# A change to a kernel

A Trainium2 kernel in raw Bass. Each change is traced through the code before it is run; then its result is given, and at the end why.

## The inputs

From the reference program:

~~~python
kernel_name = 'mk_vit_tower_cls_d4_tok_img1024_r4_e944b1'
~~~

The reference program's inputs, by name, type and shape:

~~~text
x: float32 [8, 256, 256, 1]
cls_tok: float32 [1, 1, 256]
L0_tok_Wa: float32 [1024, 1]
L0_tok_ba: float32 [1]
L0_tok_Wd1: float32 [3072, 3]
L0_tok_bd1: float32 [3]
L0_tok_Wd2: float32 [12288, 3]
L0_tok_bd2: float32 [3]
L0_tok_Wd3: float32 [49152, 3]
L0_tok_bd3: float32 [3]
L0_attn_Wk: float32 [64, 256]
L0_attn_Wv: float32 [64, 256]
L0_attn_Wq: float32 [64, 256]
L0_attn_Wg: float32 [1, 256]
L0_attn_bg: float32 [1]
L0_attn_Wo: float32 [256, 64]
L0_ffn_norm_scale: float32 [256]
L0_ffn_w_router: float32 [8, 256]
L0_ffn_w_up: float32 [8, 1024, 256]
L0_ffn_w_down: float32 [8, 256, 512]
L1_attn_Wq_down: float32 [256, 1024]
L1_attn_Wk_down: float32 [256, 1024]
L1_attn_Wv_down: float32 [256, 1024]
L1_attn_Wq_up_c: float32 [64, 8]
L1_attn_Wq_up_e: float32 [64, 8]
L1_attn_Wk_up_c: float32 [64, 8]
L1_attn_Wk_up_e: float32 [64, 8]
L1_attn_Wv_up: float32 [64, 16]
L1_attn_Wc: float32 [256, 256]
L1_ffn_w_router: float32 [16, 256]
L1_ffn_gate_up_proj: float32 [16, 256, 1024]
L1_ffn_down_proj: float32 [16, 512, 256]
L1_ffn_w_gate: float32 [512, 256]
L1_ffn_w_up: float32 [512, 256]
L1_ffn_w_down: float32 [256, 512]
L2_attn_Win_f: float32 [1024, 256]
L2_attn_convw_f: float32 [512, 4]
L2_attn_convb_f: float32 [512]
L2_attn_Wx_f: float32 [80, 512]
L2_attn_Wdt_f: float32 [512, 16]
L2_attn_bdt_f: float32 [512]
L2_attn_Alog_f: float32 [512, 32]
L2_attn_Dp_f: float32 [512]
L2_attn_Wout_f: float32 [256, 512]
L2_attn_ln_g_f: float32 [256]
L2_attn_ln_b_f: float32 [256]
L2_attn_Win_b: float32 [1024, 256]
L2_attn_convw_b: float32 [512, 4]
L2_attn_convb_b: float32 [512]
L2_attn_Wx_b: float32 [80, 512]
L2_attn_Wdt_b: float32 [512, 16]
L2_attn_bdt_b: float32 [512]
L2_attn_Alog_b: float32 [512, 32]
L2_attn_Dp_b: float32 [512]
L2_attn_Wout_b: float32 [256, 512]
L2_attn_ln_g_b: float32 [256]
L2_attn_ln_b_b: float32 [256]
L2_attn_Wfuse: float32 [256, 512]
L2_attn_bfuse: float32 [256]
L2_ffn_gate_w: float32 [8, 256]
L2_ffn_down_w: float32 [8, 64, 256]
L2_ffn_down_b: float32 [8, 64]
L2_ffn_up_w: float32 [8, 256, 64]
L2_ffn_up_b: float32 [8, 256]
L3_attn_W_Q: float32 [256, 256]
L3_attn_W_K: float32 [256, 256]
L3_attn_W_V: float32 [256, 256]
L3_attn_W_K_prime: float32 [256, 256]
L3_attn_W_O: float32 [256, 256]
L3_attn_alpha: float32 []
L3_ffn_router_w: float32 [32, 256]
L3_ffn_router_b: float32 [32]
L3_ffn_weights1: float32 [32, 256, 64]
L3_ffn_bias1: float32 [32, 64]
L3_ffn_weights2: float32 [32, 64, 256]
L3_ffn_bias2: float32 [32, 256]
~~~

## The kernel

This version passes the check below. Parts that the changes do not touch are left out, as marked.

~~~python
from contextlib import ExitStack
import numpy as np
import concourse.bass as bass
from concourse import mybir
F32 = mybir.dt.float32
BF16 = mybir.dt.bfloat16
U32 = mybir.dt.uint32
ALU = mybir.AluOpType
ACT = mybir.ActivationFunctionType
AX = mybir.AxisListType.X
P = 128
B = 8
# ... lines 13 to 15 left out
T = IMG + 1
# ... lines 17 to 19 left out
class Turn:
    def __init__(self, i, per, credit=0):
        self.i, self.per, self.credit = i, per, credit
    def __call__(self, n):
        return self.i * self.per + (n + self.credit)
def signal(nc, ctx, name):
    return ctx.enter_context(nc.semaphore(name))
# ... lines 27 to 39 left out
def settle(eng, k):
    eng.sem_inc(k.passed, 1)
# ... lines 42 to 69 left out
def section_tokens(nc, k, img, wa, wd, tok_b):
    rows = [IMG >> l for l in range(4)]
    cols = [8 >> l for l in range(4)]
    BB = 2
    G = 32
    with ExitStack() as ctx:
        sb = lambda name, shape: ctx.enter_context(nc.sbuf_tensor("tok_" + name, shape, F32))
# ... lines 77 to 97 left out
        with nc.Block() as block:
# ... lines 99 to 122 left out
            def _(dve):
# ... lines 124 to 133 left out
                for l in (1, 2, 3):
                    R, N = cols[l], rows[l]
                    L, Hh = lo[:, :, 0:R, 0:2 * N], hi[:, :, 0:R, 0:2 * N]
                    nc.vector.tensor_tensor(L, src[:, :, 0::2, :], src[:, :, 1::2, :], ALU.add)
                    link(nc.vector.tensor_tensor(Hh, src[:, :, 0::2, :], src[:, :, 1::2, :], ALU.subtract))
                    for bb in range(BB):
# ... lines 140 to 144 left out
                        last = nc.vector.tensor_tensor(det[l][:, bb, 2], H0, H1, ALU.subtract)
# ... lines 146 to 181 left out
                for bb in range(BB):
                    nc.vector.tensor_scalar_mul(low[3][:, bb], low[3][:, bb], ex[:, 18 + bb:19 + bb])
                    for j, l in enumerate((3, 2, 1)):
                        for s in range(3):
                            at = j * 6 + bb * 3 + s
                            last = nc.vector.tensor_scalar_mul(det[l][:, bb, s], det[l][:, bb, s], ex[:, at:at + 1])
                link(last)
                for l in (3, 2, 1):
                    R, N = cols[l], rows[l]
                    for bb in range(BB):
# ... lines 192 to 196 left out
                        last = nc.vector.tensor_tensor(H1, det[l][:, bb, 1], det[l][:, bb, 2], ALU.subtract)
                    link(last)
                    dst = low[l - 1] if l > 1 else pix
                    for bb in range(BB):
                        L, Hh = lo[:, bb, 0:R, 0:2 * N], hi[:, bb, 0:R, 0:2 * N]
                        nc.vector.tensor_tensor(dst[:, bb, 0::2, :], L, Hh, ALU.add)
                        last = nc.vector.tensor_tensor(dst[:, bb, 1::2, :], L, Hh, ALU.subtract)
# ... lines 204 to 209 left out
def layer_norm(nc, k, block, after=None):
    sq, rstd, ps = [k.ln_sq, k.ln_cen], k.ln_rstd, k.ln_ps
# ... lines 212 to 271 left out
def section_memory(nc, k, wqv, wk, wg, bg, wo):
# ... lines 273 to 276 left out
    with ExitStack() as ctx:
        sb = lambda name, shape: ctx.enter_context(nc.sbuf_tensor("mem_" + name, shape, F32))
        ps = lambda name, shape: ctx.enter_context(nc.psum_tensor("mem_" + name, shape, F32))
# ... lines 280 to 289 left out
        p_s, p_r = ps("ps", [P, BANK]), ps("pr", [P, BANK])
# ... lines 291 to 295 left out
        with nc.Block() as block:
# ... lines 297 to 382 left out
            def _(act):
# ... lines 384 to 406 left out
                nc.scalar.activation(gate[:], p_z[0:B, 0:T], ACT.Exp, bias=nbg[0:B, :], scale=-1.0).then_inc(s["exp_gate"], 1)
# ... lines 408 to 419 left out
            def _(dve):
                link = Link(dve, k.dve_link)
                def columns(i):
                    dve.wait_ge(s["spread"], i + 1)
                    nc.vector.tensor_scalar(dec[:, i % 2, 0:T], p_c[:, 0:T], ccol[:, 0, i:i + 1], 0.0, ALU.subtract, ALU.min)
                    nc.vector.tensor_scalar(dec[:, i % 2, T:S3], p_c[:, P:T], ccol[:, 1, i:i + 1], 0.0, ALU.subtract, ALU.min).then_inc(s["cols"], 1)
# ... lines 426 to 438 left out
                dve.wait_ge(s["w_in"], 16 * 5)
# ... lines 440 to 461 left out
RING, NB, NE = 3, 6, 4
# ... lines 463 to 501 left out
def section_attention(nc, k, tag, causal, scale, con, w_q, w_k, w_v, w_o, fold=None, rope=None, w_k2=None, alpha=None):
# ... lines 503 to 506 left out
    with ExitStack() as ctx:
        sb = lambda name, shape, dt=F32: ctx.enter_context(nc.sbuf_tensor(tag + "_" + name, shape, dt))
        ps = lambda name, shape: ctx.enter_context(nc.psum_tensor(tag + "_" + name, shape, F32))
# ... lines 510 to 524 left out
        maskb, eyeb = sb("maskb", [P, 2, 3 * P], BF16), sb("eyeb", [P, P], BF16)
# ... lines 526 to 536 left out
        free = [signal(nc, ctx, tag + "_free%d" % n) for n in range(RING)]
# ... lines 538 to 541 left out
        def read_out(eng, *key):
            eng.wait_ge(free[order[key] % RING], order[key] // RING + 1)
        def bank(*key):
            return ring[:, order[key] % RING]
        def released(ins, *key):
            ins.then_inc(free[order[key] % RING], 1)
# ... lines 548 to 553 left out
        with nc.Block() as block:
            @block.sync
            def _(sp):
                ld = lambda dst, src: sp.dma_start(dst, src).then_inc(s["w_in"], 16)
# ... lines 558 to 576 left out
            def _(pool):
                def last_token(i):
                    pool.wait_ge(k.ln_free, i + 2)
                    if i >= 2:
                        read_out(pool, "v", i - 2)
                    nc.gpsimd.tensor_copy(xl[:, i % 2], k.x[:, :, i, T - 1:T].broadcast_to([P, C, HEADS])).then_inc(s["xl_in"], 1)
                def last_value(i):
# ... lines 584 to 586 left out
                    nc.gpsimd.tensor_tensor(vlb[:, i % 2, :, :, 0:DH], vr[:, i % 2].rearrange("p (g j d) -> p g j d", j=J4, d=DH),
                                            eye16.rearrange("p (g j) -> p g j", j=J4).unsqueeze(3).broadcast_to([HEADS, G, J4, DH]), ALU.mult).then_inc(s["vl_in"], 1)
                def last_columns(u):
# ... lines 590 to 596 left out
                    hs = slice(J4 * g, J4 * g + J4)
# ... lines 598 to 613 left out
            def _(pe):
                taken = [0]
                def take(*key):
# ... lines 617 to 619 left out
                    if n >= RING:
                        pe.wait_ge(free[n % RING], n // RING)
# ... lines 622 to 625 left out
                pe.wait_ge(s["w_in"], 16 * n_in)
# ... lines 627 to 639 left out
                def project(u):
                    i, g = u // G, u % G
                    cols = slice(g * P, g * P + P)
# ... lines 643 to 661 left out
                def scores(u, a, jp):
# ... lines 663 to 670 left out
                    b1, b2 = (u + 1) % NB, u % NB
# ... lines 672 to 758 left out
                def last_out(i):
# ... lines 760 to 808 left out
            def _(act):
# ... lines 810 to 834 left out
                def take_values(u, a):
# ... lines 836 to 839 left out
                    nc.scalar.copy(os_[:, u % 2, a, :], po[:, ua % 2, 0:256]).then_inc(s["os_in"], 1)
# ... lines 841 to 879 left out
            def _(dve):
# ... lines 881 to 890 left out
                dve.wait_ge(s["w_in"], 16 * n_in)
# ... lines 892 to 964 left out
                def last_query_max(i):
                    done(dve, "lq", i)
                    link(nc.vector.tensor_reduce(mlq[:], bank("lq", i)[0:HEADS, 0:A, 0:T], AX, ALU.max))
                    nc.vector.tensor_scalar(nlq[:, i % 2, :], mlq[:], -scale, None, ALU.mult).then_inc(s["nlq_in"], 1)
# ... lines 969 to 1016 left out
                    if 0 <= u + 1 < U:
                        lower_query(u + 1)
        clear(nc, k, [*s.values(), *free])
DI, NS_, RK, KC = 512, 32, 16, 4
DJ = DI // P
NQ_ = 8
QN = NS_ // NQ_
# ... lines 1024 to 1029 stand in the diff
        w_in, w_x = sb("win", [P, C, 2 * DI]), sb("wx", [P, DJ, 2 * NS_ + RK])
        w_dt = sb("wdt", [2 * NS_ + RK, DI])
        w_out, w_fu = sb("wout", [P, DJ, D]), sb("wfu", [P, C, D])
        cols = sb("cols", [P, 2, DJ, KC + 3])
        a_n = sb("an", [P, 2, DJ, NS_])
        lnc = sb("lnc", [P, 2, 3, C])
        eye3 = sb("eye3", [3 * NS_, NS_])
        sel = sb("sel", [3 * NS_, NS_, P], BF16)
        uc2, zs2, dt2, dtu2 = (sb(n, [P, 2, DJ, T]) for n in ("uc", "zs", "dt", "dtu"))
# ... lines 1039 to 1057 stand in the diff
        SUB = 4 * NCH
        def image(u, d):
            return u - B * d
        def units(eng, body):
            body(0, 0, 0, None, 0)
            with eng.Fori(0, B // 2 - 1) as m:
                body(2 * m + 1, 1, 0, 0, 0)
# ... lines 1065 to 1071 left out
        def per_unit(eng, sem, u, per):
            n = [0]
            def link(ins):
                n[0] += 1
                assert n[0] <= per
                ins.then_inc(sem, 1)
                eng.wait_ge(sem, u * per + n[0])
            return link
        with nc.Block() as block:
            @block.sync
            def _(sp):
# ... lines 1083 to 1086 left out
                for dst, src in first:
                    sp.dma_start(dst, src).then_inc(s["w_in"], 16)
                sp.wait_ge(s["proj_done"], 8 * B)
                sp.wait_ge(s["xd_done"], B)
                sp.wait_ge(s["dt_done"], DJ * B)
                for dst, src in ((w_in[:], b["win"]), (w_x[:], b["wx"]), (w_dt[2 * NS_:], b["wdt"])):
                    sp.dma_start(dst, src).then_inc(s["in_back"], 16)
                sp.wait_ge(s["o_done"], B)
                sp.wait_ge(s["f_done"], B)
                for dst, src in ((w_out[:], b["wout"]), (w_fu[:], b["wfu"])):
                    sp.dma_start(dst, src).then_inc(s["out_back"], 16)
            @block.gpsimd
            def _(pool):
                pool.wait_ge(k.ln_free, B + 1)
                pool.sem_inc(s["hc_done"], 4)
                def take(u, d):
                    dst = k.xb[:, :, 0:T] if d == 0 else k.xb[:, :, T - 1::-1]
                    nc.gpsimd.tensor_copy(dst, k.x[:, :, bass.ds(image(u, d), 1), :].rearrange("p c o t -> p c (o t)")).then_inc(s["x_in"], 1)
                def lead(v):
                    nc.gpsimd.memset(e2[:, :, 0:3], 0.0)
                    nc.gpsimd.memset(dt2[:, v, :, 0:2], 0.0)
                    nc.gpsimd.memset(dtu2[:, v, :, 0:1], 0.0).then_inc(s["lead"], 1)
                def taps(u, v, pair):
                    link = per_unit(pool, s["conv_link"], u * 2 + pair, KC - 1)
                    pool.wait_ge(s["proj_free"], Turn(u, 8, 2)(2 * pair + 2))
# ... lines 1112 to 1114 left out
                def cut(u, m):
                    pool.wait_ge(s["part_set"], 2 * u + m + 1)
                    r = slice(0, 2 * NS_)
                    nc.gpsimd.tensor_tensor(rank[r, :], rank[r, :], part[:, m, :], ALU.subtract).then_inc(s["part_cut"], 1)
                def soften(u, v, j):
                    link = per_unit(pool, s["soft_link"], u * DJ + j, 5)
                    if j == 0:
                        pool.wait_ge(s["dt_exp"], u + 1)
                    link(nc.gpsimd.tensor_tensor(e1[:, j, :], e1[:, j, :], dtu2[:, v, j, :], ALU.mult))
                    link(nc.gpsimd.tensor_tensor(e1[:, j, :], e1[:, j, :], e2[:, j, :], ALU.subtract))
                    settle(pool, k)
                    link(nc.gpsimd.tensor_scalar_max(e1[:, j, :], e1[:, j, :], 0.0))
# ... lines 1127 to 1132 stand in the diff
                        j, q = n // QN, n % QN
                        if j == 0:
                            pool.wait_ge(s["c_free"], c_free(NQ_ * (q + 1)))
                        for half in range(2):
                            part_ = slice(4 * half, 4 * half + 4)
                            pool.wait_ge(s["b_free"], scanned(4 * n + 2 * half + 2))
                            if half == 0:
# ... lines 1140 to 1150 stand in the diff
                            if n == 3:
                                pool.wait_ge(s["dt_set"], Turn(u, DJ)(DJ))
                                settle(pool, k)
                                lead(1 - v)
                            if n in (5, 6):
                                taps(u + 1, 1 - v, n - 5)
                            if n in (9, 10):
# ... lines 1158 to 1161 left out
                                soften(u + 1, 1 - v, 1)
                take(0, 0)
                lead(0)
                for pair in range(2):
                    taps(0, 0, pair)
                for m in range(2):
                    cut(0, m)
# ... lines 1169 to 1174 stand in the diff
                pe.wait_ge(s["sel_set"], 1)
                pe.wait_ge(s["w_in"], 16 * 13)
                def project(u, n):
                    pe.wait_ge(s["proj_free"], Turn(u, 8, 2)(n - 1))
                    for c in range(C):
                        ins = nc.tensor.matmul(pm[:, n % 2, 0:T], w_in[:, c, n * P:n * P + P], k.xb[:, c, 0:T], start=(c == 0), stop=(c == C - 1))
                    ins.then_inc(s["proj_done"], 1)
                def b_c_rank(u, v):
                    pe.wait_ge(s["proj_free"], Turn(u, 8, 2)(8))
                    pe.wait_ge(s["uc_done"], u + 1)
                    for j in range(DJ):
                        ins = nc.tensor.matmul(pm[0:2 * NS_ + RK, 0, 0:T], w_x[:, j, :], uc2[:, v, j, :], start=(j == 0), stop=(j == DJ - 1))
                    ins.then_inc(s["xd_done"], 1)
                def time_step(u, j):
                    if j == 0:
                        pe.wait_ge(s["xd_out"], u + 1)
                    r = slice(2 * NS_, 2 * NS_ + RK)
                    if j >= 2:
                        pe.wait_ge(s["dt_free"], Turn(u, DJ)(j if j == 3 else 1))
# ... lines 1194 to 1208 stand in the diff
                    if m % 2 == 0:
                        pe.wait_ge(s["hc_done"], Turn(u, 2 * NCH, 4)(2 * n + m // 2 + 1))
                    if m == 0 and q == 0:
# ... lines 1212 to 1223 stand in the diff
                    if m == 3:
                        ins.then_inc(s["o_done"], 1)
                def mean(u):
                    pe.wait_ge(s["o_out"], u + 1)
                    for c in range(C):
                        ins = nc.tensor.matmul(pm[:, 1, 0:T], k.mean[:], k.ln_sq[:, c, :], start=(c == 0), stop=(c == C - 1))
                    ins.then_inc(s["t_done"], 1)
                def variance(u):
                    pe.wait_ge(s["sqd"], u + 1)
                    for c in range(C):
                        ins = nc.tensor.matmul(pm[:, 1, 0:T], k.mean[:], k.ln_sq[:, c, :], start=(c == 0), stop=(c == C - 1))
                    ins.then_inc(s["var"], 1)
                def fuse(u, c):
                    pe.wait_ge(s["normed"], u + 1)
                    for cc in range(C):
                        ins = nc.tensor.matmul(pm[:, c, 0:T], w_fu[:, cc, c * P:c * P + P], k.ln_cen[:, cc, :], start=(cc == 0), stop=(cc == C - 1))
                    if c == 0:
                        ins.then_inc(s["f_done"], 1)
                def body(u, v, d, before, after):
# ... lines 1243 to 1249 stand in the diff
                                spread_b(u, v, 4 * n + m + 2)
                            elif after is not None:
                                spread_b(u + 1, 1 - v, 4 * n + m + 2 - SUB)
                            if n >= 2:
                                total(u, n - 2, m)
                            elif before is not None:
                                total(u - 1, NCH - 2 + n, m)
                            if n < QN:
                                spread_c(u, v, NQ_ * n + 2 * m)
                                spread_c(u, v, NQ_ * n + 2 * m + 1)
                            if after is not None:
                                if (n, m) == (4, 0):
                                    if (after, d) == (1, 0):
                                        pe.wait_ge(s["in_back"], 16 * 3)
                                    pe.wait_ge(s["x_in"], u + 2)
                                    pe.wait_ge(s["c_free"], Turn(u, NS_, 2)(NS_))
                                if n in (4, 5) and m in (0, 2):
                                    project(u + 1, 2 * (n - 4) + m // 2)
                                if (n, m) in ((7, 1), (7, 2)):
                                    if m == 1 and before is not None:
# ... lines 1270 to 1274 left out
                                    b_c_rank(u + 1, 1 - v)
                                if n == 10 and m < 2:
                                    if m == 1 and before is not None:
                                        pe.wait_ge(s["cent"], u)
                                    time_step(u + 1, m)
                                if (n, m) in ((11, 0), (12, 0)):
                                    time_step(u + 1, n - 9)
# ... lines 1282 to 1288 stand in the diff
                                        if after is not None:
                                            pe.wait_ge(s["proj_free"], Turn(u + 1, 8, 2)(DJ))
                                        else:
                                            pe.wait_ge(s["c_free"], Turn(u, NS_, 2)(NS_))
                                    outward(u - 1, 1 - v, m)
                                if (n, m) == (9, 1):
                                    mean(u - 1)
                                if (n, m) == (11, 1):
                                    if after is not None:
                                        pe.wait_ge(s["dt_free"], Turn(u + 1, DJ)(2))
# ... lines 1299 to 1301 left out
                                if (n, m) == (13, 0):
                                    if after is not None:
                                        pe.wait_ge(s["dt_free"], Turn(u + 1, DJ)(DJ))
                                    fuse(u - 1, 0)
                    if (before, d) == (0, 1):
                        pe.wait_ge(s["out_back"], 16 * 2)
                pe.wait_ge(s["x_in"], 1)
                for n in range(8):
                    project(0, n)
# ... lines 1311 to 1317 stand in the diff
                last = UN - 1
                for n in (NCH - 2, NCH - 1):
                    for m in range(4):
                        total(last, n, m)
                pe.wait_ge(s["f_out"], last + 2)
                for m in range(4):
                    outward(last, 1, m)
                mean(last)
                variance(last)
                fuse(last, 1)
                fuse(last, 0)
            @block.scalar
            def _(act):
                ln_scalar(act)
                link = Link(act, k.act_link)
                act.wait_ge(s["w_in"], 16 * 13)
                act.wait_ge(s["rates"], 1)
                link(nc.scalar.activation(a_n[:], a_n[:], ACT.Exp))
                link(nc.scalar.mul(a_n[:], a_n[:], -1.0))
                act.sem_inc(s["proj_free"], 2)
                act.sem_inc(s["c_free"], 2)
                def take_u(u, v, d, n):
                    if n == 0:
                        act.wait_ge(s["lead"], u + 1)
                    act.wait_ge(s["proj_done"], Turn(u, 8)(n + 1))
                    for m, dst in enumerate((e2[:, n, 3:T], dt2[:, v, n, 2:T], dtu2[:, v, n, 1:T])):
                        nc.scalar.activation(dst, pm[:, n % 2, 0:T - (KC - 1 - m)], ACT.Copy, scale=cols[:, d, n, m:m + 1])
                    nc.scalar.activation(e1[:, n, :], pm[:, n % 2, 0:T], ACT.Identity, bias=cols[:, d, n, KC:KC + 1], scale=cols[:, d, n, KC - 1:KC]).then_inc(s["proj_free"], 1)
                def take_z(u, v):
                    for n in range(DJ):
                        act.wait_ge(s["proj_done"], Turn(u, 8)(DJ + n + 1))
                        nc.scalar.activation(zs2[:, v, n, :], pm[:, n % 2, 0:T], ACT.Silu).then_inc(s["proj_free"], 1)
                    act.wait_ge(s["conv_link"], Turn(u, 2 * (KC - 1))(2 * (KC - 1)))
                    nc.scalar.activation(uc2[:, v], e1[:], ACT.Silu).then_inc(s["uc_done"], 1)
                    act.preload_act_table_set("natural_log_exp_and_others")
                def take_rank(u):
                    act.wait_ge(s["xd_done"], u + 1)
                    nc.scalar.copy(rank[:], pm[0:2 * NS_ + RK, 0, 0:T]).then_inc(s["xd_out"], 1)
                    act.wait_ge(s["xd_out"], u + 1)
                    nc.scalar.copy(part[:, 0, :], rank[0:2 * NS_, :]).then_inc(s["part_set"], 1)
                def second(u):
                    act.wait_ge(s["part_cut"], 2 * u + 1)
                    nc.scalar.copy(part[:, 1, :], rank[0:2 * NS_, :]).then_inc(s["part_set"], 1)
                def stack(u, v):
                    act.wait_ge(s["part_cut"], 2 * u + 2)
# ... lines 1363 to 1366 left out
                    ins.then_inc(s["stacked"], 1)
                def take_dt(u, v, d, j):
                    act.wait_ge(s["dt_done"], Turn(u, DJ)(j + 1))
                    src = pm[:, int(j == 1), 0:T]
                    nc.scalar.activation(dt2[:, v, j, :], src, ACT.Relu, bias=cols[:, d, j, KC + 1:KC + 2])
                    nc.scalar.activation(e1[:, j, :], src, ACT.Abs, bias=cols[:, d, j, KC + 1:KC + 2]).then_inc(s["dt_free"], 1)
                def soften(u, v):
                    hlink = per_unit(act, s["act_head"], u, 2)
                    act.wait_ge(s["dt_free"], Turn(u, DJ)(DJ))
# ... lines 1376 to 1379 left out
                def take_out(u):
                    act.wait_ge(s["o_done"], u + 1)
                    nc.scalar.copy(k.ln_sq[:], pm[:, :, 0:T]).then_inc(s["o_out"], 1)
                def square(u):
                    act.wait_ge(s["cent"], u + 1)
                    nc.scalar.activation(k.ln_sq[:], k.ln_cen[:], ACT.Square).then_inc(s["sqd"], 1)
                def root(u):
                    act.wait_ge(s["var"], u + 1)
                    per_unit(act, s["act_tail"], u, 1)(nc.scalar.activation(k.ln_rstd[:], pm[:, 1, 0:T], ACT.Ln, bias=k.eps[:, 0:1]))
                    nc.scalar.activation(pm[:, 1, 0:T], k.ln_rstd[:], ACT.Exp, scale=-0.5).then_inc(s["std"], 1)
                def affine(u, d):
                    act.wait_ge(s["scaled"], u + 1)
                    for c in range(C):
                        ins = nc.scalar.activation(k.ln_cen[:, c, :], k.ln_cen[:, c, :], ACT.Identity, bias=lnc[:, d, 1, c:c + 1], scale=lnc[:, d, 0, c:c + 1])
                    ins.then_inc(s["normed"], 1)
                def decay(u, v, d, n, m, free):
                    j, q = n // QN, n % QN
                    if q == 0 and m == 0:
                        act.wait_ge(s["dt_set"], Turn(u, DJ)(j + 1))
                    if free is not None:
# ... lines 1400 to 1417 stand in the diff
                            take_u(u + 1, 1 - v, after, 3)
                        if n == 7 and before is not None:
                            take_out(u - 1)
                        if n == 10 and before is not None:
                            square(u - 1)
                        if n == 11 and before is not None:
                            root(u - 1)
                        if n == 12 and before is not None:
                            affine(u - 1, before)
                        for m in range(4):
                            free = Turn(u, SUB, 4)(4 * (n - 1) + m + 1) if n or before is not None else None
                            if n + 1 < NCH:
                                decay(u, v, d, n + 1, m, free)
                            elif after is not None:
                                decay(u + 1, 1 - v, after, 0, m, free)
                            if n < QN:
# ... lines 1434 to 1445 stand in the diff
                            if n == 5:
                                take_u(u + 1, 1 - v, after, 1)
                                take_u(u + 1, 1 - v, after, 2)
                            if n == 7:
                                take_z(u + 1, 1 - v)
                            if n == 9:
                                take_rank(u + 1)
                            if n == 10:
                                take_dt(u + 1, 1 - v, after, 0)
                                take_dt(u + 1, 1 - v, after, 1)
                                second(u + 1)
                            if n == 11:
                                take_dt(u + 1, 1 - v, after, 2)
                            if n == 12:
                                take_dt(u + 1, 1 - v, after, 3)
                                soften(u + 1, 1 - v)
# ... lines 1462 to 1468 stand in the diff
                take_rank(0)
                for j in range(DJ):
                    take_dt(0, 0, 0, j)
# ... lines 1472 to 1483 stand in the diff
                affine(last, 1)
            @block.vector
            def _(dve):
# ... lines 1487 to 1492 stand in the diff
                nc.vector.tensor_copy(sel[:], eye3[:].unsqueeze(2).broadcast_to([3 * NS_, NS_, P])).then_inc(s["sel_set"], 1)
                dve.sem_inc(s["b_free"], 4)
                dve.sem_inc(s["y_free"], 2)
                dve.sem_inc(s["ys_done"], 2)
# ... lines 1497 to 1505 stand in the diff
                def scale(u):
                    dve.wait_ge(s["std"], u + 1)
                    nc.vector.tensor_tensor(k.ln_cen[:], k.ln_cen[:], pm[:, 1, 0:T].unsqueeze(1).broadcast_to([P, C, T]), ALU.mult).then_inc(s["scaled"], 1)
                def add(u, d):
                    dve.wait_ge(s["f_done"], u + 1)
                    for c in range(C):
                        hb = k.h[:, c, bass.ds(image(u, d), 1), :].rearrange("p o t -> p (o t)")
                        if d == 0:
                            ins = nc.vector.scalar_tensor_tensor(out=hb, in0=pm[:, c, 0:T], scalar=lnc[:, 0, 2, c:c + 1], in1=hb, op0=ALU.add, op1=ALU.add)
                        else:
                            ins = nc.vector.tensor_tensor(hb, hb, pm[:, c, T - 1::-1], ALU.add)
                    ins.then_inc(s["f_out"], 1)
                def product(u, v, p):
                    j = p // (4 * QN)
                    if p % (4 * QN) == 0:
# ... lines 1521 to 1527 stand in the diff
                        j = n // QN
                        for m in range(4):
                            p = 4 * n + m
                            if p + 1 < SUB:
                                product(u, v, p + 1)
                            elif after is not None:
# ... lines 1534 to 1552 stand in the diff
                                    scale(u - 1)
                                if (n, m) == (13, 2):
                                    add(u - 1, before)
                product(0, 0, 0)
# ... lines 1557 to 1562 stand in the diff
        clear(nc, k, s.values())
def section_adapters(nc, k, w_g, w_d, b_d, w_u, b_u):
    E, BN = 8, 64
    HC = E * BN // P
    with ExitStack() as ctx:
        sb = lambda name, shape, dt=F32: ctx.enter_context(nc.sbuf_tensor("ada_" + name, shape, dt))
        ps = lambda name, shape: ctx.enter_context(nc.psum_tensor("ada_" + name, shape, F32))
# ... lines 1570 to 1574 left out
        st = sb("st", [B, 4])
# ... lines 1576 to 1583 left out
        py = k.ln_ps
        s = {n: signal(nc, ctx, "ada_" + n) for n in "w_in pooled logits sm_in sm_out diag_set spread gates_set h_done h_act h_scaled y_done y_out".split()}
        ln_tensor, ln_scalar, ln_vector = layer_norm(nc, k, None)
        with nc.Block() as block:
            @block.sync
            def _(sp):
                for dst, src in ((wg[:], w_g), (wd[:], w_d), (wu[:], w_u), (bd[:], b_d), (bu[:], b_u), (iota[:], k.iota[0:E].partition_broadcast(P))):
                    sp.dma_start(dst, src).then_inc(s["w_in"], 16)
            @block.tensor
            def _(pe):
                def down(i, half):
                    if i:
                        pe.wait_ge(s["h_act"], 2 * i + half - 1)
# ... lines 1597 to 1610 left out
                pe.wait_ge(s["w_in"], 16 * 6)
# ... lines 1612 to 1625 left out
            def _(act):
                ln_scalar(act)
                act.wait_ge(s["sm_in"], 1)
                nc.scalar.activation(ex[:], lg[:], ACT.Exp).then_inc(s["sm_out"], 1)
                act.wait_ge(s["w_in"], 16 * 6)
# ... lines 1631 to 1640 left out
            def _(dve):
# ... lines 1642 to 1646 left out
                def scale(i):
# ... lines 1648 to 1660 left out
                nc.vector.tensor_scalar(lg[:], pl[0:B, 0:E], st[:, 0:1], None, ALU.subtract).then_inc(s["sm_in"], 1)
                dve.wait_ge(s["w_in"], 16 * 6)
# ... lines 1663 to 1677 left out
                nc.vector.tensor_tensor(diag[:], wt[:].unsqueeze(1).broadcast_to([B, B, E]), k.ident[0:B, 0:B].unsqueeze(2).broadcast_to([B, B, E]), ALU.mult).then_inc(s["diag_set"], 1)
# ... lines 1679 to 1695 left out
NCK = -(-NTOK // P)
# ... lines 1697 to 1699 left out
NCK = -(-NTOK // P)
def chunk_width(m):
    return min(P, NTOK - m * P)
def section_sparse(nc, k, tag, E, top, w_router, w_up, w_down, b_router=None, scale=None, shared=False):
# ... lines 1704 to 1712 left out
    with ExitStack() as ctx:
        sb = lambda name, shape, dt=F32: ctx.enter_context(nc.sbuf_tensor(tag + "_" + name, shape, dt))
        ps = lambda name, shape: ctx.enter_context(nc.psum_tensor(tag + "_" + name, shape, F32))
# ... lines 1716 to 1725 left out
        mx, st, gt = sb("mx", [P, 2, NCK]), sb("st", [P, NCK]), sb("gt", [P, 3, NCK])
# ... lines 1727 to 1776 left out
        with nc.Block() as block:
            @block.sync
            def _(sp):
# ... lines 1780 to 1782 left out
                if rms:
                    sp.dma_start(sc[:], scale).then_inc(s["r_in"], 16)
# ... lines 1785 to 1790 left out
                sp.dma_start(x_dram.rearrange("(r p) d -> p r d", p=P), zero[:].unsqueeze(1).broadcast_to([P, NBLK, D])).then_inc(s["zeroed"], 16)
# ... lines 1792 to 1839 left out
            def _(pe):
                def mean(i):
                    if i >= 2:
                        pe.wait_ge(s["cent"], i - 1)
# ... lines 1844 to 1846 left out
                def variance(i):
                    pe.wait_ge(s["sqd"], i + 1)
# ... lines 1849 to 1852 left out
                    ins.then_inc(s["var"], 1)
                def turn_and_route(i):
                    if i == 0:
                        pe.wait_ge(s["rw_set"], 1)
                    for m in chunks_of[i]:
                        w = chunk_width(m)
                        at = slice(m * P, m * P + w)
                        pe.wait_ge(s["free"], i + 1)
# ... lines 1861 to 1979 left out
            def _(act):
                act.preload_act_table_set("natural_log_exp_and_others")
                def square(i):
                    act.wait_ge(s["cent"], i + 1)
                    if i >= 2:
                        act.wait_ge(s["var"], i - 1)
                    nc.scalar.activation(sq[i % 2][:], k.x[:, :, i, :], ACT.Square).then_inc(s["sqd"], 1)
                def root(i):
                    act.wait_ge(s["var"], i + 1)
                    if i >= 2:
                        act.wait_ge(s["free"], i - 1)
# ... lines 1991 to 1994 left out
                    nc.scalar.activation(rstd[:, i % 2], rstd[:, i % 2], ACT.Exp, scale=-0.5).then_inc(s["std"], 1)
                def take_tokens(i):
                    for m in chunks_of[i]:
                        w = chunk_width(m)
                        act.wait_ge(s["turned"], m + 1)
                        nc.scalar.copy(tok[0:w, m, :], pl[0:w, m % 2, 0:2 * E + D]).then_inc(s["tok_out"], 1)
# ... lines 2001 to 2009 left out
                if glu:
                    act.wait_ge(s["gate_in"], 1)
                    nc.scalar.activation(gt[:, 2, :], gt[:, 2, :], ACT.Exp).then_inc(s["exp_in"], 1)
                if top == "sigmoid1":
                    act.wait_ge(s["gate_set"], 1)
                    act.wait_ge(s["tok_out"], NCK)
                    for m in range(NCK):
                        w = chunk_width(m)
                        nc.scalar.activation(tok[0:w, m, rows], tok[0:w, m, rows], ACT.Copy, scale=gt[0:w, 0, m:m + 1]).then_inc(s["tok_set"], 1)
# ... lines 2019 to 2027 left out
                def take_rows(b):
# ... lines 2029 to 2031 left out
                    nc.scalar.copy(xt[:, b % 2].rearrange("p c t -> p (c t)"), px(b)[:, 0:D]).then_inc(s["xt_in"], 1)
# ... lines 2033 to 2043 left out
                def take_result(b):
# ... lines 2045 to 2047 left out
                    nc.scalar.activation(yo[:, b % YR, :], pl[:, 1, 0:D], ACT.Copy if glu else ACT.Relu).then_inc(s["y_in"], 1)
# ... lines 2049 to 2060 left out
            def _(dve):
# ... lines 2062 to 2082 left out
                def center(i):
                    dve.wait_ge(s["mean"], i + 1)
                    nc.vector.tensor_tensor(k.x[:, :, i, :], k.h[:, :, i, :], pu[:, i % 2, 0, 0:T].unsqueeze(1).broadcast_to([P, C, T]), ALU.subtract).then_inc(s["cent"], 1)
                def normalize(i):
                    dve.wait_ge(s["std"], i + 1)
# ... lines 2088 to 2098 left out
                    ins.then_inc(s["free"], 1)
# ... lines 2100 to 2216 left out
def build(nc, a, out, last):
    with ExitStack() as ctx:
        sb = lambda name, shape, dt=F32: ctx.enter_context(nc.sbuf_tensor(name, shape, dt))
# ... lines 2220 to 2232 left out
        k.ident = sb("ident", [P, P])
# ... lines 2234 to 2236 left out
        k.ln_ps = ctx.enter_context(nc.psum_tensor("ln_ps", [P, 2, BANK], F32))
# ... lines 2238 to 2300 left out
def layouts(i):
# ... lines 2302 to 2351 left out
    a["sel"] = np.tile(np.eye(NS_, dtype=np.float32), (3, 1))
# ... lines 2353 to 2379 left out
~~~

## The check

Each version is built for the chip and then run in the instruction-level simulator with its race detector on. The run must end, and the outputs must be finite and agree with the reference within bounds. A version can fail by a data race, a semaphore race, a deadlock, NaN or inf, wrong values, a read of memory that it has not written, or a refusal by the build. The simulator fills memory that was never written with NaN and refuses most reads of bytes that still belong to an earlier tile.

## Change 1, to the kernel above

~~~diff
--- before.py
+++ after.py
@@ -1024,6 +1024,7 @@
 TU = T + KC - 1
 def section_mamba(nc, k, con, dirs, bfuse):
     UN = 2 * B
+    L = T - 1
     with ExitStack() as ctx:
         sb = lambda name, shape, dt=F32: ctx.enter_context(nc.sbuf_tensor("ssm_" + name, shape, dt))
         ps = lambda name, shape: ctx.enter_context(nc.psum_tensor("ssm_" + name, shape, F32))
@@ -1039,19 +1040,22 @@
         part = sb("part", [2 * NS_, 2, T], BF16)
         bst2, cst2 = sb("bst", [3 * NS_, 2, T], BF16), sb("cst", [3 * NS_, 2, T], BF16)
         rank = sb("rank", [2 * NS_ + RK, T])
-        cb = sb("cb", [P, NS_, T])
+        cb = sb("cb", [P, NS_, L])
         eyeb = sb("eyeb", [3 * NS_, NS_], BF16)
-        b0 = sb("b0", [P, 2, NS_])
-        da = sb("da", [P, 2, NQ_, T - 1])
-        hs = sb("hs", [P, 2, NQ_, T])
-        hc = sb("hc", [P, 2, NQ_, T])
+        da = sb("da", [P, 2, NQ_, L])
+        hs = sb("hs", [P, 2, NQ_, L])
+        hc = sb("hc", [P, 2, NQ_, L])
+        bc_l = sb("bcl", [P, 2, 2, NS_])
+        h_l = sb("hl", [P, 2, DJ, NS_])
+        da_l, t_l = sb("dal", [P, DJ, NS_]), sb("tl", [P, DJ, NS_])
+        y_l = sb("yl", [P, 2, DJ])
         e1, e2 = sb("e1", [P, DJ, T]), sb("e2", [P, DJ, T])
-        pb = ps("pb", [P, 4, 2, T - 1])
+        pb = ps("pb", [P, 4, 2, L])
         py = ps("py", [P, 2, BANK])
         pm = k.ln_ps
-        names = ("w_in sel_set rates in_back out_back x_in proj_done proj_free lead uc_done xd_done xd_out part_set part_cut stacked first_done first_out h_first dt_done "
+        names = ("w_in sel_set rates in_back out_back x_in proj_done proj_free lead uc_done xd_done xd_out part_set part_cut stacked last_bc last_out rate_l decay_l sum_l y_last z_last dt_done "
                  "dt_free dt_exp dt_set c_done c_free b_done b_free da_done b_set hc_done y_free ys_done o_done o_out "
-                 "t_done cent sqd var std scaled normed f_done f_out conv_link soft_link main_link act_head act_tail").split()
+                 "t_done cent sqd var std scaled normed f_done f_out conv_link soft_link last_link main_link act_head act_tail").split()
         s = {n: signal(nc, ctx, "ssm_" + n) for n in names}
         ln_tensor, ln_scalar, ln_vector = layer_norm(nc, k, None)
         NCH = DJ * QN
@@ -1127,6 +1131,17 @@
                     link(nc.gpsimd.tensor_tensor(e1[:, j, :], e1[:, j, :], e2[:, j, :], ALU.add))
                     link(nc.gpsimd.tensor_tensor(dt2[:, v, j, :], dt2[:, v, j, :], e1[:, j, :], ALU.add))
                     nc.gpsimd.tensor_tensor(dtu2[:, v, j, :], dt2[:, v, j, :], uc2[:, v, j, :], ALU.mult).then_inc(s["dt_set"], 1)
+                def last_rate(u, v, d):
+                    nc.gpsimd.tensor_tensor(da_l[:], a_n[:, d], dt2[:, v, :, L:T].broadcast_to([P, DJ, NS_]), ALU.mult).then_inc(s["rate_l"], 1)
+                def last_token(u, v):
+                    link = per_unit(pool, s["last_link"], u, 3)
+                    over_j = lambda ap: ap.unsqueeze(1).broadcast_to([P, DJ, NS_])
+                    link(nc.gpsimd.tensor_tensor(t_l[:], dtu2[:, v, :, L:T].broadcast_to([P, DJ, NS_]), over_j(bc_l[:, v, 0]), ALU.mult))
+                    pool.wait_ge(s["decay_l"], u + 1)
+                    settle(pool, k)
+                    link(nc.gpsimd.tensor_tensor(h_l[:, v], h_l[:, v], da_l[:], ALU.mult))
+                    link(nc.gpsimd.tensor_tensor(t_l[:], t_l[:], h_l[:, v], ALU.add))
+                    nc.gpsimd.tensor_tensor(t_l[:], t_l[:], over_j(bc_l[:, v, 1]), ALU.mult).then_inc(s["sum_l"], 1)
                 def body(u, v, d, before, after):
                     scanned, summed, c_free = Turn(u, SUB, 4), Turn(u, NCH, 2), Turn(u, NS_, 2)
                     for n in range(NCH):
@@ -1140,11 +1155,17 @@
                                 pool.wait_ge(s["y_free"], summed(n - 1))
                             else:
                                 settle(pool, k)
+                                nc.gpsimd.tensor_copy(h_l[:, v, j, q * NQ_:q * NQ_ + NQ_], hs[:, n % 2, :, L - 1])
                             nc.gpsimd.tensor_tensor(hc[:, n % 2, part_], hs[:, n % 2, part_], cb[:, q * NQ_ + 4 * half:q * NQ_ + 4 * half + 4, :], ALU.mult).then_inc(s["hc_done"], 1)
                         if n == 0:
                             soften(u, v, 2)
                         if n == 2:
                             soften(u, v, 3)
+                        if before is not None:
+                            if n == 1:
+                                last_rate(u - 1, 1 - v, before)
+                            if n == 3:
+                                last_token(u - 1, 1 - v)
                         if after is not None:
                             if n == 1:
                                 take(u + 1, after)
@@ -1169,6 +1190,8 @@
                 for j in range(2):
                     soften(0, 0, j)
                 units(pool, body)
+                last_rate(UN - 1, 1, 1)
+                last_token(UN - 1, 1)
             @block.tensor
             def _(pe):
                 ln_tensor(pe)
@@ -1194,15 +1217,17 @@
                     nc.tensor.matmul(pm[:, int(j == 1), 0:T], w_dt[r, j * P:j * P + P], rank[r, :], start=True, stop=True).then_inc(s["dt_done"], 1)
                 def spread_c(u, v, n):
                     pe.wait_ge(s["c_free"], Turn(u, NS_, 2)(n - 1))
-                    nc.tensor.matmul(pm[:, n % 2, 0:T], sel[:, n, :], cst2[:, v, :], start=True, stop=True).then_inc(s["c_done"], 1)
-                def first_b(u, v):
+                    nc.tensor.matmul(pm[:, n % 2, 0:L], sel[:, n, :], cst2[:, v, 0:L], start=True, stop=True).then_inc(s["c_done"], 1)
+                def spread_last(u, v):
                     pe.wait_ge(s["stacked"], u + 1)
-                    nc.tensor.matmul(pm[:, 0, 0:NS_], bst2[:, v, 0:1].broadcast_to([3 * NS_, P]), eyeb[:], start=True, stop=True).then_inc(s["first_done"], 1)
+                    for m, src in enumerate((bst2, cst2)):
+                        ins = nc.tensor.matmul(pm[:, 0, m * NS_:m * NS_ + NS_], src[:, v, L:T].broadcast_to([3 * NS_, P]), eyeb[:], start=True, stop=True)
+                    ins.then_inc(s["last_bc"], 1)
                 def spread_b(u, v, p):
                     pe.wait_ge(s["b_free"], Turn(u, SUB, 4)(p - 3))
                     for o in range(2):
                         st = 2 * (p % (NS_ // 2)) + o
-                        ins = nc.tensor.matmul(pb[:, p % 4, o, :], sel[:, st, :], bst2[:, v, 1:T], start=True, stop=True)
+                        ins = nc.tensor.matmul(pb[:, p % 4, o, :], sel[:, st, :], bst2[:, v, 0:L], start=True, stop=True)
                     ins.then_inc(s["b_done"], 1)
                 def total(u, n, m):
                     j, q = n // QN, n % QN
@@ -1212,12 +1237,13 @@
                         pe.wait_ge(s["ys_done"], Turn(u, DJ, 2)(j - 1))
                     for o in range(2):
                         st = 2 * m + o
-                        ins = nc.tensor.matmul(py[:, j % 2, 0:T], k.ident[:], hc[:, n % 2, st, :], start=(q == 0 and st == 0), stop=(q == QN - 1 and st == NQ_ - 1))
+                        ins = nc.tensor.matmul(py[:, j % 2, 0:L], k.ident[:], hc[:, n % 2, st, :], start=(q == 0 and st == 0), stop=(q == QN - 1 and st == NQ_ - 1))
                     if m == 3:
                         ins.then_inc(s["y_free"], 1)
                 def outward(u, v, m):
                     if m == 0:
                         pe.wait_ge(s["ys_done"], Turn(u, DJ, 2)(DJ))
+                        pe.wait_ge(s["z_last"], u + 1)
                     c = m // 2
                     for j in (2 * (m % 2), 2 * (m % 2) + 1):
                         ins = nc.tensor.matmul(pm[:, c, 0:T], w_out[:, j, c * P:c * P + P], zs2[:, v, j, :], start=(j == 0), stop=(j == DJ - 1))
@@ -1243,7 +1269,7 @@
                     if before is not None:
                         pe.wait_ge(s["f_out"], u + 1)
                     pe.wait_ge(s["dt_free"], Turn(u, DJ)(DJ))
-                    pe.wait_ge(s["first_out"], u + 1)
+                    pe.wait_ge(s["last_out"], u + 1)
                     for n in range(NCH):
                         for m in range(4):
                             if 4 * n + m + 2 < SUB:
@@ -1282,7 +1308,7 @@
                                 if (n, m) == (14, 2):
                                     if before is not None:
                                         pe.wait_ge(s["f_out"], u + 2)
-                                    first_b(u + 1, 1 - v)
+                                    spread_last(u + 1, 1 - v)
                             if before is not None:
                                 if n == 6:
                                     if m == 0:
@@ -1311,7 +1337,7 @@
                 b_c_rank(0, 0)
                 for j in range(DJ):
                     time_step(0, j)
-                first_b(0, 0)
+                spread_last(0, 0)
                 for p in range(2):
                     spread_b(0, 0, p)
                 units(pe, body)
@@ -1400,18 +1426,14 @@
                         act.wait_ge(s["b_free"], free)
                     for o in range(2):
                         st = q * NQ_ + 2 * m + o
-                        ins = nc.scalar.activation(da[:, n % 2, 2 * m + o, :], dt2[:, v, j, 1:T], ACT.Exp, scale=a_n[:, d, j, st:st + 1])
+                        ins = nc.scalar.activation(da[:, n % 2, 2 * m + o, 1:L], dt2[:, v, j, 1:L], ACT.Exp, scale=a_n[:, d, j, st:st + 1])
                     ins.then_inc(s["da_done"], 1)
-                def take_first(u, v):
-                    act.wait_ge(s["first_done"], u + 1)
-                    nc.scalar.copy(b0[:, v, :], pm[:, 0, 0:NS_]).then_inc(s["first_out"], 1)
-                def start(u, v, n, free):
-                    j, q = n // QN, n % QN
-                    if n == 0:
-                        act.wait_ge(s["first_out"], u + 1)
-                    if free is not None:
-                        act.wait_ge(s["hc_done"], free)
-                    nc.scalar.activation(hs[:, n % 2, :, 0], b0[:, v, q * NQ_:q * NQ_ + NQ_], ACT.Copy, scale=dtu2[:, v, j, 0:1]).then_inc(s["h_first"], 1)
+                def take_last(u, v):
+                    act.wait_ge(s["last_bc"], u + 1)
+                    nc.scalar.copy(bc_l[:, v], pm[:, 0, 0:2 * NS_].rearrange("p (m n) -> p m n", m=2)).then_inc(s["last_out"], 1)
+                def decay_last(u):
+                    act.wait_ge(s["rate_l"], u + 1)
+                    nc.scalar.activation(da_l[:], da_l[:], ACT.Exp).then_inc(s["decay_l"], 1)
                 def body(u, v, d, before, after):
                     for n in range(NCH):
                         if n == 6 and after is not None:
@@ -1434,12 +1456,9 @@
                                 for o in range(2):
                                     st = NQ_ * n + 2 * m + o
                                     act.wait_ge(s["c_done"], Turn(u, NS_)(st + 1))
-                                    nc.scalar.copy(cb[:, st, :], pm[:, st % 2, 0:T]).then_inc(s["c_free"], 1)
-                        free = Turn(u, 2 * NCH, 4)(2 * n) if n or before is not None else None
-                        if n + 1 < NCH:
-                            start(u, v, n + 1, free)
-                        elif after is not None:
-                            start(u + 1, 1 - v, 0, free)
+                                    nc.scalar.copy(cb[:, st, :], pm[:, st % 2, 0:L]).then_inc(s["c_free"], 1)
+                        if n == 2 and before is not None:
+                            decay_last(u - 1)
                         if after is not None:
                             if n == 4:
                                 take_u(u + 1, 1 - v, after, 0)
@@ -1462,7 +1481,7 @@
                             if n == 13:
                                 stack(u + 1, 1 - v)
                             if n == 14:
-                                take_first(u + 1, 1 - v)
+                                take_last(u + 1, 1 - v)
                 for n in range(DJ):
                     take_u(0, 0, 0, n)
                 take_z(0, 0)
@@ -1472,12 +1491,12 @@
                 second(0)
                 soften(0, 0)
                 stack(0, 0)
-                take_first(0, 0)
+                take_last(0, 0)
                 for m in range(4):
                     decay(0, 0, 0, 0, m, None)
-                start(0, 0, 0, None)
                 units(act, body)
                 last = UN - 1
+                decay_last(last)
                 take_out(last)
                 square(last)
                 root(last)
@@ -1487,6 +1506,7 @@
                 ln_vector(dve)
                 dve.wait_ge(k.ln_free, B + 1)
                 link = Link(dve, k.dve_link)
+                link(nc.vector.memset(da[:, :, :, 0:1], 0.0))
                 dve.wait_ge(s["w_in"], 16 * 13)
                 nc.vector.tensor_scalar_min(a_n[:], a_n[:], 83.0).then_inc(s["rates"], 1)
                 nc.vector.tensor_copy(eyeb[:], eye3[:])
@@ -1497,9 +1517,20 @@
                 dve.sem_inc(s["f_out"], 2)
                 def out_chunk(u, v, d, j):
                     dve.wait_ge(s["y_free"], Turn(u, NCH, 2)((j + 1) * QN))
-                    nc.vector.scalar_tensor_tensor(out=py[:, j % 2, 0:T], in0=uc2[:, v, j, :], scalar=cols[:, d, j, KC + 2:KC + 3], in1=py[:, j % 2, 0:T], op0=ALU.mult, op1=ALU.add).then_inc(s["main_link"], 1)
+                    nc.vector.scalar_tensor_tensor(out=py[:, j % 2, 0:L], in0=uc2[:, v, j, 0:L], scalar=cols[:, d, j, KC + 2:KC + 3], in1=py[:, j % 2, 0:L], op0=ALU.mult, op1=ALU.add).then_inc(s["main_link"], 1)
                     dve.wait_ge(s["main_link"], Turn(u, DJ)(j + 1))
-                    nc.vector.tensor_tensor(zs2[:, v, j, :], zs2[:, v, j, :], py[:, j % 2, 0:T], ALU.mult).then_inc(s["ys_done"], 1)
+                    nc.vector.tensor_tensor(zs2[:, v, j, 0:L], zs2[:, v, j, 0:L], py[:, j % 2, 0:L], ALU.mult).then_inc(s["ys_done"], 1)
+                def out_last(u, v, d, step):
+                    if step == 0:
+                        dve.wait_ge(s["sum_l"], u + 1)
+                        nc.vector.tensor_reduce(y_l[:, 0, :], t_l[:], AX, ALU.add)
+                        nc.vector.tensor_tensor(y_l[:, 1, :], uc2[:, v, :, L], cols[:, d, :, KC + 2], ALU.mult).then_inc(s["y_last"], 1)
+                    if step == 1:
+                        dve.wait_ge(s["y_last"], 2 * u + 1)
+                        nc.vector.tensor_tensor(y_l[:, 0, :], y_l[:, 0, :], y_l[:, 1, :], ALU.add).then_inc(s["y_last"], 1)
+                    if step == 2:
+                        dve.wait_ge(s["y_last"], 2 * u + 2)
+                        nc.vector.tensor_tensor(zs2[:, v, :, L], zs2[:, v, :, L], y_l[:, 0, :], ALU.mult).then_inc(s["z_last"], 1)
                 def center(u):
                     dve.wait_ge(s["t_done"], u + 1)
                     nc.vector.tensor_tensor(k.ln_cen[:], k.ln_sq[:], pm[:, 1, 0:T].unsqueeze(1).broadcast_to([P, C, T]), ALU.subtract).then_inc(s["cent"], 1)
@@ -1521,7 +1552,7 @@
                         dve.wait_ge(s["dt_set"], Turn(u, DJ)(j + 1))
                     b2 = pb[:, p % 4]
                     dve.wait_ge(s["b_done"], Turn(u, SUB)(p + 1))
-                    nc.vector.tensor_tensor(b2, b2, dtu2[:, v, j:j + 1, 1:T].broadcast_to([P, 2, T - 1]), ALU.mult).then_inc(s["b_set"], 1)
+                    nc.vector.tensor_tensor(b2, b2, dtu2[:, v, j:j + 1, 0:L].broadcast_to([P, 2, L]), ALU.mult).then_inc(s["b_set"], 1)
                 def body(u, v, d, before, after):
                     for n in range(NCH):
                         q = n % QN
@@ -1534,19 +1565,17 @@
                                 product(u + 1, 1 - v, 0)
                             if m % 2 == 0:
                                 dve.wait_ge(s["hc_done"], Turn(u, 2 * NCH, 4)(2 * n + m // 2 - 3))
-                            if m == 0:
-                                dve.wait_ge(s["h_first"], Turn(u, NCH)(n + 1))
                             dve.wait_ge(s["da_done"], Turn(u, SUB)(p + 1))
                             dve.wait_ge(s["b_set"], Turn(u, SUB)(p + 1))
-                            for o in range(2):
-                                st = 2 * m + o
-                                ins = nc.vector.tensor_tensor_scan(hs[:, n % 2, st, 1:T], da[:, n % 2, st, :], pb[:, p % 4, o, :], hs[:, n % 2, st, 0:1], ALU.mult, ALU.add)
-                            ins.then_inc(s["b_free"], 1)
+                            two = lambda ap: ap.rearrange("p s t -> p (s t)")
+                            nc.vector.tensor_tensor_scan(two(hs[:, n % 2, 2 * m:2 * m + 2, :]), two(da[:, n % 2, 2 * m:2 * m + 2, :]), two(pb[:, p % 4]), 0.0, ALU.mult, ALU.add).then_inc(s["b_free"], 1)
                             if m == 0 and q == 2 and j:
                                 out_chunk(u, v, d, j - 1)
                             if before is not None:
                                 if (n, m) == (2, 0):
                                     out_chunk(u - 1, 1 - v, before, DJ - 1)
+                                if n == 5 and m < 3:
+                                    out_last(u - 1, 1 - v, before, m)
                                 if (n, m) == (9, 3):
                                     center(u - 1)
                                 if (n, m) == (11, 2):
@@ -1557,6 +1586,8 @@
                 units(dve, body)
                 last = UN - 1
                 out_chunk(last, 1, 1, DJ - 1)
+                for step in range(3):
+                    out_last(last, 1, 1, step)
                 center(last)
                 scale(last)
                 add(last, 1)
~~~

### Trace

1. Hunks in order.
- `L = T - 1` = 1024 - see step 2 for the value of T.
- `cb`, `da`, `hs`, `hc`, `pb` sized to L; `b0` removed; new SBUF `bc_l`, `h_l`, `da_l`, `t_l`, `y_l`; semaphores `first_done first_out h_first` replaced by `last_bc last_out rate_l decay_l sum_l y_last z_last last_link`.
- Pool: new `last_rate`, `last_token`; a copy of `hs[..., L - 1]` into `h_l`; calls at n == 1, n == 3 and in the tail.
- PE: `spread_c`, `spread_b`, `total` on 0:L; `spread_last` writes `pm[:, 0, 0:64]`; `outward` waits on `z_last`; `last_out` replaces `first_out`.
- ACT: `decay` writes `da[..., 1:L]`; `take_last`, `decay_last` added; `start` removed; `cb` copy on 0:L.
- DVE: memset of `da[:, :, :, 0:1]`; `out_chunk` and `product` on 0:L; `out_last`; one scan over two states; `h_first` wait removed.

2. Sizes. `S3`, `p_c[:, P:T]` and `pm[:, n % 2, 0:T]` put T inside one 512-column bank, so the 1024 in step 1 is wrong. `po[..., 0:256]` and `pb` point to T = 257, L = 256; the `IMG` line is left out. `pb[:, p % 4]` is then 2 × 256 fp32 = one bank, the same shape as before. QN = 4, NCH = 16, SUB = 64. SBUF gains about 0.5 + 1 + 0.5 + 0.5 KiB and loses a column from `cb`, `hs`, `hc`: growth is small.

3. Arithmetic of the fused scan. The state starts at 0.0. Column 0 of each state has `da` = 0 from the memset, and `decay` never writes that column, so h = 0·h + b resets at the seam. `pb` now holds B·dtu for tokens 0:L, which covers the first token that `start` supplied. Token L is h_l·exp(a_n·dt) + dtu·B, times C, summed over states, plus uc·D, times z. That matches `out_chunk`.

4. Removed waits. `start` waited on `hc_done` before writing `hs[..., 0]`; the scan now writes that column. The scan for chunk n, m = 0 waits `Turn(u, 32, 4)(2n - 3)` = 32u + 2n + 1: credit 4 plus 2n − 3 increments, i.e. up to chunk n − 2, half 0. For m = 2 it is chunk n − 2, half 1. Is the seed column needed elsewhere? The scan's initial value is now an immediate, so `h_first` guards no seed column.

5. The new `h_l` copy. It stands in the `else` branch, half == 1:
`pool.wait_ge(s["b_free"], scanned(4 * n + 2 * half + 2))`, `settle`, `tensor_copy(h_l[...], hs[:, n % 2, :, L - 1])`, then the `hc` multiply with `.then_inc(s["hc_done"], 1)`.
Read after write: for half 1 the wait is 64u + 4n + 4 + 4, all four scans of chunk n, so all eight states are written. That side closes on the `b_free` wait.

6. Does anything hold back the next writer of the bytes the copy reads? The copy reads states 0..7 of slot n % 2. The next writer is chunk n + 2. Take u = 0, n = 0:
- Pool half 0 multiply raises `hc_done` 4 → 5.
- Pool then issues the copy (no increment) and the half 1 multiply, 5 → 6.
- DVE chunk 2, m = 0 waits `2·2 + 0 − 3 + 4` = 5, and its scan writes `hs[:, 0, 0:2, :]`, column L − 1 included. m = 1 has no `hc_done` wait and writes states 2:4.
- The value 5 comes from an instruction issued before the copy, so it says nothing about the copy.
- Other waits of that scan: `da_done` ≥ 9 comes from `decay(u, .., n + 1 = 2, m = 0, free)`, whose `free` is `b_free` ≥ 4·0 + 0 + 1 + 4, a DVE semaphore. `b_set` follows `b_done`, from `spread_b(.., p = 8)`, issued in PE's n = 1, m = 2.
- PE before that point: `total` runs only for n ≥ 2 when `before` is None, so no `hc_done` wait is passed. `spread_c` waits on `c_free`, from ACT.

7. Middle trip, n = 8. The scan of chunk 10, m = 0 is p = 40, preceded by `product(41)`, which needs `spread_b(41)` from PE's n = 9, m = 3. PE has by then run `total(u, 7, m)`, waiting `hc_done` for chunk 7 half 1. On PE, chunk 8's half 1 is awaited only in `total(u, 8, 2)` at PE n = 10, m = 2, which precedes `spread_b(45)`, later than scans 40 and 41. DVE's `out_chunk` waits on `y_free` of chunk (j+1)·4 − 1, also older. So states 0..3 of `hs[:, n % 2, :, L - 1]` are read by Pool's copy and rewritten by DVE's scan with no chain between them. States 4..7 are covered by the m = 2 wait, whose increment sits on the multiply after the copy. At the last chunks (n = 14, 15) the writer is chunk 0 or 1 of unit u + 1: wait 32(u+1) + 1 = 4 + 32u + 29, chunk 14 half 0, the same gap. In the old code half 1 read only `part_` = 4:8, which is why the count sufficed. This is an unordered write-after-read, first at u = 0, chunk 0 against chunk 2.

8. `last_rate`. It reads `dt2[:, v, :, L:T]` of unit u − 1 at n == 1; all four `soften` calls for that unit ran a unit earlier. `lead(1 - v)` at n == 3 touches columns 0:2 only, and ACT's `take_u` overwrites that slot after `lead` ≥ u + 2, an increment issued after `last_token`. `da_l` is rewritten after the previous `last_token`'s `link`. ACT's Exp waits `rate_l`; Pool waits `decay_l`. The chain is whole.

9. `last_token`. `bc_l[:, v]` is written by `take_last` at ACT n == 14 of the unit before. Pool has no `last_out` wait, but PE waits `last_out` ≥ u + 1 at body start, and Pool's `c_free` wait follows PE's `spread_c`; ordered through that chain. `t_l` rewrite against DVE's reduce of the previous unit: the reduce precedes scans whose `b_free` Pool awaits. In the tail, `h_l` copies of n = 15 precede the `decay_l` wait, which follows the later `last_rate`.

10. PE and PSUM. Both `spread_last` matmuls use `start=True` in one bank. The Trainium skill, PSUM — Partial Sum Buffer, states that this clears bits, not data, so both 32-column results stand. `outward` waits `z_last` ≥ u at n = 6; DVE raises it at n = 5, m = 2, after `sum_l` from Pool n == 3, after `decay_l` from ACT n == 2, after `rate_l` from Pool n == 1. Each step needs only earlier chunks, so no cycle forms.

11. Operands. The scan has one PSUM tensor input; new Pool operands are all SBUF. The rearranged `(s t)` views are contiguous since rows are exactly L. The memset is linked on DVE before any scan.

12. Weighing. Values are right if the copy runs in time, and counts give no deadlock. The one fault found is step 6: the Pool copy of `hs[:, n % 2, :, L - 1]` against the DVE scan two chunks later, released by the half 0 count. The missing order holds on every schedule and is met in the first unit. The forecast is a data race on `hs`.

Verdict before the run: it fails with a data race (chance of passing: 5 in 100).

### Result

The version failed with a data race.

~~~text
RaceCondition: Single-core race (core 0)
WRITE(ssm_hs) without proper synchronization with prior op READ(ssm_hs) which is Pool instruction #199, but this WRITE is only synchronized with Pool instructions through #198.
Prior Instruction I-11728 :  PL TensorCopy out=[dt.float32@ssm_hl_set:[[256, 128], [1, 8]]] in=[dt.float32@ssm_hs_set+255:[[4096, 128], [256, 8]]] 
Current Instruction I-23017 : DVE TensorScalarPtr wait:S[ssm_b_set]>=9 out=[dt.float32@ssm_hs_set:[[4096, 128], [1, 512]]] in=[dt.float32@ssm_da_set:[[4096, 128], [1, 512]], 0, dt.float32@ssm_pb_set:[[2048, 128], [1, 512]]] op0=AluOpType.mult reverse0=False op1=AluOpType.add reverse1=False apply_transpose=False is_tensor_scalar_addr=False is_scalar_tensor_tensor=True is_tensor_tensor_scan=True negate_second_output=False  update:S[ssm_b_free]++1
~~~

## Trying a fix

Step 6 found it: Pool #199 is the eight-state `h_l` copy from `hs+255`, #198 the half 0 multiply whose `hc_done` increment admits the two-state DVE scan waiting on `b_set` ≥ 9. Copying each half's four states before that half's multiply puts every read under its count.

~~~diff
--- before.py
+++ after.py
@@ -1156,5 +1156,5 @@
                             else:
                                 settle(pool, k)
-                                nc.gpsimd.tensor_copy(h_l[:, v, j, q * NQ_:q * NQ_ + NQ_], hs[:, n % 2, :, L - 1])
+                            nc.gpsimd.tensor_copy(h_l[:, v, j, q * NQ_ + 4 * half:q * NQ_ + 4 * half + 4], hs[:, n % 2, part_, L - 1])
                             nc.gpsimd.tensor_tensor(hc[:, n % 2, part_], hs[:, n % 2, part_], cb[:, q * NQ_ + 4 * half:q * NQ_ + 4 * half + 4, :], ALU.mult).then_inc(s["hc_done"], 1)
                         if n == 0:
~~~

Half 0 waits for scans m = 0 and 1, which write exactly the states its copy reads; half 1 likewise. The increments and their counts stay, and each multiply now follows its copy on Pool. `last_token` still reads `h_l` only after `decay_l`, later than both copies. No space is added. The remaining risk is a second fault that the first hid, chiefly in the last-token chain, though its waits recount cleanly. Chance of passing: 85 in 100.

The patched version passed the check.

The run confirms that the copy split in halves passes the check; the patched version was not run on a chip. This cures the fault: each read of `hs` now precedes the `hc_done` increment that frees its states. No wait or increment is added and no part of the change is given up; the single copy becomes two, one in each half.

## Why change 1 failed

The rule comes from the code: DVE's `hc_done` count releases states 0:4 once half 0 is done, so, with that wait unchanged, every read of them must be done before that increment. Before the change half 1 read only `part_` = 4:8.

A chip is exposed too (not run): by the Trainium skill, Trainium Architecture — The Big Picture, engines synchronize only through semaphores, so a late copy could put chunk 2's states into `h_l`.

The trace in hindsight. Steps 6 and 7 decided it. Step 1's "`L = T - 1` = 1024" is false: L = 256, as step 2 corrected, though step 2 inferred T with the `IMG` line left out. Step 7's "the same gap" is not settled for chunk 14 by the printed lines: `product(u + 1, 1 - v, 0)` waits for `dt_set` before the next unit's first scan, and the call of `soften` that raises it is left out. Step 8's "ran a unit earlier" is not exact for all four calls: `soften(u + 1, 1 - v, 1)` runs the one for j = 1 a unit before that, which is still early enough.

To carry over. When a buffer is released in parts by a counted semaphore and a new read is added, compare the slice it reads with the increment that frees each part: the read must be done before the increment the next writer of those bytes waits for, or that writer needs a wait that follows the read.
